# A change to a kernel

A Trainium2 kernel in raw Bass. Each change is traced through the code before it is run; then its result is given, and at the end why.

## The inputs

The reference program's inputs, by name, type and shape:

~~~text
L0_attn_x: float32 [4, 512, 128]
L0_attn_Wq: float32 [128, 128]
L0_attn_bq: float32 [128]
L0_attn_Wk: float32 [128, 128]
L0_attn_bk: float32 [128]
L0_attn_Wv: float32 [128, 128]
L0_attn_bv: float32 [128]
L0_ffn_W_enc: float32 [128, 256]
L0_ffn_b_enc: float32 [256]
L0_ffn_W_s2c: float32 [256, 64]
L0_ffn_b_s2c: float32 [64]
L0_ffn_Wr: float32 [64, 8]
L0_ffn_br: float32 [8]
L0_ffn_W1: float32 [8, 64, 128]
L0_ffn_b1: float32 [8, 128]
L0_ffn_W2: float32 [8, 128, 64]
L0_ffn_b2: float32 [8, 64]
L0_ffn_W_c2s: float32 [64, 256]
L0_ffn_b_c2s: float32 [256]
L0_ffn_W_dec: float32 [256, 128]
L0_ffn_b_dec: float32 [128]
L0_ffn_ln_g: float32 [128]
L0_ffn_ln_b: float32 [128]
~~~

## The kernel

This version passes the check below. Parts that the changes do not touch are left out, as marked.

~~~python
from contextlib import ExitStack
import concourse.bass as bass
from concourse import mybir
ALU = mybir.AluOpType
ACT = mybir.ActivationFunctionType
AX_X = mybir.AxisListType.X
F32 = mybir.dt.float32
F32R = mybir.dt.float32r
BF16 = mybir.dt.bfloat16
U32 = mybir.dt.uint32
P = 128
EPS = 1e-5
# ... lines 13 to 18 left out
):
    B, S, D = x.shape
    H = W_enc.shape[1]
    M = W_s2c.shape[1]
    E = Wr.shape[1]
    EH = W1.shape[2]
    T = S // P
    HC = H // P
    assert D == P and EH == P and M == 64 and E == 8 and T * D == 512 and E * M == 512
    SCALE = float(D) ** -0.5
    R_Q, R_K, R_ENC, R_C2S, R_B1 = 0, 1, 2, 2 + HC, 2 + 2 * HC
    R_S2C = R_B1 + E
    ROWS = R_S2C + 1
    x_dram = x.rearrange("b (p t) d -> b p t d", t=T)
    out_dram = out.rearrange("b (p t) d -> b p t d", t=T)
    with ExitStack() as ctx:
        def sb(name, shape, dt=F32):
            return ctx.enter_context(nc.sbuf_tensor(name, shape, dt))
        def psum(name):
            return ctx.enter_context(nc.psum_tensor(name, [P, 512], F32))
        def sem(name):
            return ctx.enter_context(nc.semaphore(name))
        ident = sb("ident", [P, P])
        ones = sb("ones", [P, P])
        ones_bf = sb("ones_bf", [P, P], BF16)
        expert_no = sb("expert_no", [P, E])
        minus_half = sb("minus_half", [P, T])
        wq = sb("wq", [P, D])
        wk = sb("wk", [P, D])
        wv = sb("wv", [P, D])
        bv_all = sb("bv_all", [P, D])
        bias_rows = sb("bias_rows", [ROWS, P])
        bias_cols = sb("bias_cols", [P, ROWS])
        bias_half = sb("bias_half", [P, 2 * HC])
        bq_scaled = sb("bq_scaled", [P, 1])
        w_enc = sb("w_enc", [P, H])
        w_s2c_raw = sb("w_s2c_raw", [P, HC, M])
        w_s2c = sb("w_s2c", [P, HC, 2, M])
        b_cont = sb("b_cont", [P, 1])
        w_r = sb("w_r", [M, E])
        br_all = sb("br_all", [P, E])
        w1_raw = sb("w1_raw", [P, E, EH])
# ... lines 61 to 67 stand in the diff
        b2_stack = sb("b2_stack", [P, E * M], BF16)
        w_c2s_raw = sb("w_c2s_raw", [P, H])
        w_c2s_hi = sb("w_c2s_hi", [P, H], F32R)
        w_c2s_lo = sb("w_c2s_lo", [P, H], F32R)
        w_dec_raw = sb("w_dec_raw", [P, HC, D])
        w_dec = sb("w_dec", [P, HC, D])
        b_dec_row = sb("b_dec_row", [1, D])
        b_dec_sum = sb("b_dec_sum", [P, D])
        b_dec_rest = sb("b_dec_rest", [P, D])
        b_dec_hi = sb("b_dec_hi", [P, D], BF16)
        b_dec_mid = sb("b_dec_mid", [P, D], BF16)
        b_dec_stack = sb("b_dec_stack", [P, D], BF16)
        g_all = sb("g_all", [P, D])
        b_all = sb("b_all", [P, D])
        x_in = sb("x_in", [P, B, T, D])
        x_mid = sb("x_mid", [P, B, T, D])
        x_out = sb("x_out", [P, B, T, D])
        xn = sb("xn", [P, 2, T, D])
        xnT = sb("xnT", [P, 2, S])
        qT = sb("qT", [P, 2, S])
        kT = sb("kT", [P, 2, S])
# ... lines 89 to 93 left out
        attn = sb("attn", [P, 2, T, D])
        hn = sb("hn", [P, 2, T, D])
# ... lines 96 to 107 left out
        pick1 = sb("pick1", [P, 2, T, E])
        pick2 = sb("pick2", [P, 2, T, E])
# ... lines 110 to 116 stand in the diff
        z = sb("z", [P, 2, T, D])
        zn = sb("zn", [P, 2, T, D])
        LN_X, LN_ATT, LN_MID, LN_DEC, LN_Z = range(5)
        stats = sb("stats", [P, 5, 2, T, 6])
        mean_var = sb("mean_var", [P, 5, 2, T, 2])
# ... lines 122 to 136 stand in the diff
            return ring[product % 3]
        d_x = [sem(f"d_x{b}") for b in range(B)]
        d_qkv = sem("d_qkv")
        d_rows = sem("d_rows")
        d_enc = sem("d_enc")
        d_s2c = sem("d_s2c")
        d_router = sem("d_router")
        d_w1 = sem("d_w1")
        d_w2 = sem("d_w2")
        d_b2 = sem("d_b2")
        d_c2s = sem("d_c2s")
        d_dec = sem("d_dec")
        d_ln = sem("d_ln")
        d_out = sem("d_out")
        g_zero = sem("g_zero")
        g_const = sem("g_const")
        g_s2c = sem("g_s2c")
# ... lines 154 to 159 stand in the diff
        pe_bdec = sem("pe_bdec")
        pe_xnT = sem("pe_xnT")
        pe_q = sem("pe_q")
        pe_k = sem("pe_k")
# ... lines 164 to 177 left out
        a_q = sem("a_q")
        a_k = sem("a_k")
        a_exp = sem("a_exp")
        a_pT = sem("a_pT")
# ... lines 182 to 185 left out
        a_h = sem("a_h")
        a_c2s = sem("a_c2s")
        v_bias = sem("v_bias")
# ... lines 189 to 191 left out
        v_c2s = sem("v_c2s")
        v_b2 = sem("v_b2")
        v_bdec = sem("v_bdec")
        v_stats = [sem(f"v_stats{n}") for n in range(5)]
        v_mv = [sem(f"v_mv{n}") for n in range(5)]
        v_xn = sem("v_xn")
# ... lines 198 to 206 stand in the diff
        v_top = sem("v_top")
        v_topno = sem("v_topno")
        v_diff = sem("v_diff")
        v_gate = sem("v_gate")
        v_gated = sem("v_gated")
        v_moe = sem("v_moe")
        v_mhi = sem("v_mhi")
        v_mparts = sem("v_mparts")
        v_z1 = sem("v_z1")
        v_z = sem("v_z")
        v_zn = sem("v_zn")
        v_out = sem("v_out")
# ... lines 219 to 237 stand in the diff
            sp.wait_ge(d_out, 16 * B)
# ... lines 239 to 275 stand in the diff
            inverse_std(LN_MID, 0)
            for b in range(B):
                if b >= 1:
                    inverse_std(LN_DEC, b - 1)
                    inverse_std(LN_Z, b - 1)
                if b + 2 < B:
                    inverse_std(LN_X, b + 2)
                if b + 1 < B:
                    inverse_std(LN_ATT, b + 1)
                    inverse_std(LN_MID, b + 1)
            inverse_std(LN_DEC, B - 1)
# ... lines 287 to 307 stand in the diff
            def q_out(b):
                act.wait_ge(pe_q, b + 1)
                nc.scalar.activation(qT[:, b % 2], ps_a[:, :], ACT.Identity, bias=bq_scaled[:, :],
                                     scale=SCALE).then_inc(a_q, 1)
            def k_out(b):
                act.wait_ge(pe_k, b + 1)
                nc.scalar.activation(kT[:, b % 2], ps_a[:, :], ACT.Identity,
                                     bias=bias_cols[:, R_K:R_K + 1]).then_inc(a_k, 1)
            def exps(b, t):
                act.wait_ge(v_max, T * b + t + 1)
                nc.scalar.activation(probs[:, b % 2, t], ps_s[t % 2][:, :], ACT.Exp, bias=neg_max[:, b % 2, t:t + 1],
                                     accum_out=prob_sum[:, b % 2, t:t + 1]).then_inc(a_exp, 1)
            def pT_out(b, t):
                act.wait_ge(pe_pT, T * b + t + 1)
                nc.scalar.activation(probsT[:, b % 2, t], ps_t[:, :].rearrange("p (k q) -> p k q", k=T),
                                     ACT.Identity).then_inc(a_pT, 1)
            def hT_out(b):
                act.wait_ge(pe_hT, b + 1)
                nc.scalar.activation(hT[:, b % 2], slot(F_HT)[:, :], ACT.Identity).then_inc(a_hT, 1)
# ... lines 327 to 330 left out
            def cont_out(b):
# ... lines 332 to 334 left out
                nc.scalar.activation(cont[:, b % 2], slot(F_CONT)[:, :], ACT.Identity,
                                     bias=b_cont[:, :]).then_inc(a_cont, 1)
            def second_exp(b):
                act.wait_ge(v_diff, b + 1)
                nc.scalar.activation(e2[:, b % 2], top_diff[:, b % 2], ACT.Exp).then_inc(a_e2, 1)
            def relu(b, e):
                act.wait_ge(pe_h, E * b + e + 1)
                if e == 0 and b >= 1:
                    act.wait_ge(pe_y, T * b)
                nc.scalar.activation(hidden[:, e], slot(F_H + e)[:, :], ACT.Relu,
                                     bias=bias_cols[:, R_B1 + e:R_B1 + e + 1]).then_inc(a_h, 1)
            def spike(b, c):
# ... lines 347 to 407 stand in the diff
                    mm = nc.tensor.transpose(ps_a[:, t * P:(t + 1) * P], xn[:, b % 2, t], ident[:, :])
                mm.then_inc(pe_xnT, 1)
            def project_q(b):
                pe.wait_ge(a_xnT, b + 1)
                if b == 0:
# ... lines 413 to 429 stand in the diff
                                 start=True, stop=True).then_inc(pe_s, 1)
            def turn_probs(b, t):
# ... lines 432 to 437 stand in the diff
                mm.then_inc(pe_pT, 1)
            def attend(b, t):
                pe.wait_ge(a_pT, T * b + t + 1)
# ... lines 441 to 456 stand in the diff
            def encode(b, c):
# ... lines 458 to 471 stand in the diff
                mm.then_inc(pe_cont, 1)
            def route(b):
                pe.wait_ge(a_cont, b + 1)
                if b == 0:
                    pe.wait_ge(d_router, 32)
                for t in range(T):
                    mm = nc.tensor.matmul(slot(F_LOGIT)[:, t * E:(t + 1) * E], cont[0:M, b % 2, t * P:(t + 1) * P],
                                          w_r[:, :], start=True, stop=True)
                mm.then_inc(pe_logit, 1)
            def hidden_units(b, e):
# ... lines 482 to 489 left out
                if e >= 3:
                    pe.wait_ge(a_h, E * b + e - 2)
                nc.tensor.matmul(slot(F_H + e)[:, :], w1_hi[:, e], cont_parts[:, b % 2], start=True, stop=False)
                nc.tensor.matmul(slot(F_H + e)[:, :], w1_lo[:, e], cont_parts[:, b % 2], start=False,
# ... lines 494 to 516 stand in the diff
                if b == 0:
                    pe.wait_ge(v_c2s, 2)
                nc.tensor.matmul(slot(F_C2S + c)[:, :], w_c2s_hi[:, c * P:(c + 1) * P], moe_parts[:, b % 2],
                                 start=True, stop=False)
                nc.tensor.matmul(slot(F_C2S + c)[:, :], w_c2s_lo[:, c * P:(c + 1) * P], moe_parts[:, b % 2],
                                 start=False, stop=True).then_inc(pe_c2s, 1)
# ... lines 523 to 529 stand in the diff
                    for c in range(HC):
# ... lines 531 to 555 stand in the diff
            scores(0, 3)
            project_k(1)
            attend(0, 1)
            turn_probs(0, 2)
            project_v(1)
# ... lines 561 to 613 stand in the diff
                expert_out(b, 3)
                if more2:
                    project_k(m)
# ... lines 617 to 624 stand in the diff
            def statistics(n, b, source):
                for t in range(T):
                    nc.vector.bn_stats(stats[:, n, b % 2, t], source(t)).then_inc(v_stats[n], 1)
# ... lines 628 to 633 stand in the diff
                return rstd[:, n, b % 2, t:t + 1]
            def x_stats(b):
                dve.wait_ge(d_x[b], 16)
                statistics(LN_X, b, lambda t: x_in[:, b, t])
            def x_norm(b):
                dve.wait_ge(g_rstd[LN_X], b + 1)
# ... lines 640 to 648 stand in the diff
                nc.vector.tensor_reduce(neg_max[:, b % 2, t:t + 1], ps_s[t % 2][:, :], AX_X, ALU.max,
                                        negate=True).then_inc(v_max, 1)
            def attn_stats(b):
                dve.wait_ge(a_exp, T * (b + 1))
                nc.vector.scalar_tensor_tensor(eps_term[:, b % 2], prob_sum[:, b % 2], EPS, prob_sum[:, b % 2],
# ... lines 654 to 674 stand in the diff
                dve.wait_ge(v_hi, b + 1)
                nc.vector.tensor_tensor(cont_parts[M:P, b % 2], cont[M:P, b % 2],
                                        cont_parts[M:P, b % 2].bitcast(F32), ALU.subtract).then_inc(v_cont, 1)
            def router_top(b):
                i = b % 2
                dve.wait_ge(pe_logit, b + 1)
                nc.vector.tensor_tensor(logits[:, i], slot(F_LOGIT)[:, 0:T * E].rearrange("p (t e) -> p t e", t=T),
                                        br_all[:, :].unsqueeze(1).to_broadcast([P, T, E]), ALU.add).then_inc(v_logit, 1)
                dve.wait_ge(v_logit, b + 1)
                for t in range(T):
                    nc.vector.max(top[:, i, t], logits[:, i, t]).then_inc(v_top, 1)
                for t in range(T):
                    dve.wait_ge(v_top, T * b + t + 1)
                    nc.vector.max_index(top_no[:, i, t], top[:, i, t], logits[:, i, t]).then_inc(v_topno, 1)
                nc.vector.tensor_tensor(top_diff[:, i], top[:, i, :, 1], top[:, i, :, 0], ALU.subtract).then_inc(v_diff, 1)
            def router_gates(b):
# ... lines 691 to 700 left out
                nc.vector.tensor_scalar(e_sum[:, i], e2[:, i], 1.0, None, ALU.add).then_inc(v_gate, 1)
# ... lines 702 to 704 left out
                nc.vector.tensor_tensor(w_second[:, i], e2[:, i], w_first[:, i], ALU.mult).then_inc(v_gate, 1)
                nc.vector.tensor_tensor(pick1[:, i], pick1[:, i], wide(w_first), ALU.mult).then_inc(v_gate, 1)
                dve.wait_ge(v_gate, count + 5)
                nc.vector.tensor_tensor(pick2[:, i], pick2[:, i], wide(w_second), ALU.mult).then_inc(v_gate, 1)
                dve.wait_ge(v_gate, count + 7)
                nc.vector.tensor_tensor(gate[:, i], pick1[:, i], pick2[:, i], ALU.add).then_inc(v_gate, 2)
            def combine(b, t):
                n = T * b + t
# ... lines 713 to 727 stand in the diff
                dve.wait_ge(v_mhi, b + 1)
                nc.vector.tensor_tensor(moe_parts[M:P, b % 2], slot(F_MT)[M:P, :],
                                        moe_parts[M:P, b % 2].bitcast(F32), ALU.subtract).then_inc(v_mparts, 1)
# ... lines 731 to 738 stand in the diff
            def dec_norm(b):
                dve.wait_ge(g_rstd[LN_DEC], b + 1)
                for t in range(T):
                    dve.wait_ge(v_z1, T * b + t + 1)
                    nc.vector.scalar_tensor_tensor(z[:, b % 2, t], z1[:, b % 2, t], inv(LN_DEC, b, t), b_all[:, :],
                                                   ALU.mult, ALU.add).then_inc(v_z, 1)
# ... lines 745 to 747 left out
            def z_norm(b):
                dve.wait_ge(g_rstd[LN_Z], b + 1)
                for t in range(T):
                    nc.vector.tensor_scalar(zn[:, b % 2, t], z[:, b % 2, t], mean(LN_Z, b, t), inv(LN_Z, b, t),
                                            ALU.subtract, ALU.mult).then_inc(v_zn, 1)
# ... lines 753 to 787 stand in the diff
                nc.vector.tensor_tensor(rest, row, hi, ALU.subtract).then_inc(s, 1)
                dve.wait_ge(s, base + 2)
                nc.vector.tensor_copy(mid, rest).then_inc(s, 1)
                dve.wait_ge(s, base + 3)
# ... lines 792 to 855 stand in the diff
            z_norm(B - 1)
# ... lines 857 to 876 left out
~~~

## The check

Each version is built for the chip and then run in the instruction-level simulator with its race detector on. The run must end, and the outputs must be finite and agree with the reference within bounds. A version can fail by a data race, a semaphore race, a deadlock, NaN or inf, wrong values, a read of memory that it has not written, or a refusal by the build. The simulator fills memory that was never written with NaN and refuses most reads of bytes that still belong to an earlier tile.

## Change 1, to the kernel above

~~~diff
--- before.py
+++ after.py
@@ -61,7 +61,7 @@
         w1_hi = sb("w1_hi", [P, E, EH], F32R)
         w1_lo = sb("w1_lo", [P, E, EH], F32R)
         w2 = sb("w2", [P, E, M])
-        b2_row = sb("b2_row", [P, E * M])
+        b2_all = sb("b2_all", [P, E * M])
         b2_rest = sb("b2_rest", [P, E * M])
         b2_hi = sb("b2_hi", [P, E * M], BF16)
         b2_mid = sb("b2_mid", [P, E * M], BF16)
@@ -110,7 +110,7 @@
         gate = sb("gate", [P, 2, T, E])
         hidden = sb("hidden", [P, E, S])
         gated = sb("gated", [P, 2, E, M])
-        moe = sb("moe", [P, 2, T, 2, M])
+        moe = sb("moe", [P, 2, T, M])
         moe_parts = sb("moe_parts", [P, 2, S], F32R)
         spikes2 = sb("spikes2", [P, 2, HC, S])
         z1 = sb("z1", [P, 2, T, D])
@@ -122,15 +122,19 @@
         eps_term = sb("eps_term", [P, 2, T])
         var_eps = sb("var_eps", [P, 5, 2, T])
         rstd = sb("rstd", [P, 5, 2, T])
+        neg_mean = sb("neg_mean", [P, 5, 2, T])
+        shift = sb("shift", [P, 5, 2, T])
+        warm = sb("warm", [P, 1])
         ps_s = [psum("ps_s0"), psum("ps_s1")]
         ps_t = psum("ps_t")
         ps_a = psum("ps_a")
         ps_o = psum("ps_o")
         ring = [psum("ps_f0"), psum("ps_f1"), psum("ps_f2")]
-        F_HT, F_ENC, F_CONT, F_LOGIT, F_H = 0, 1, 1 + HC, 2 + HC, 3 + HC
+        F_ENC, F_CONT, F_LOGIT, F_H = 0, HC, 1 + HC, 2 + HC
         F_Y = F_H + E
         F_MT = F_Y + T
-        F_C2S = F_MT + 1
+        F_HT = F_MT + 1
+        F_C2S = F_HT + 1
         F_DEC = F_C2S + HC
         assert (F_DEC + 1) % 3 == 0
         def slot(product):
@@ -154,6 +158,13 @@
         g_dec = sem("g_dec")
         g_zero_rows = sem("g_zero_rows")
         g_eps = [sem(f"g_eps{n}") for n in range(5)]
+        g_shift = [sem(f"g_shift{n}") for n in range(5)]
+        g_warm = sem("g_warm")
+        v_negm = [sem(f"v_negm{n}") for n in range(5)]
+        v_k0 = sem("v_k0")
+        a_attn = sem("a_attn")
+        a_hn = sem("a_hn")
+        a_warm = sem("a_warm")
         g_rstd = [sem(f"g_rstd{n}") for n in range(5)]
         pe_bias = sem("pe_bias")
         pe_bcont = sem("pe_bcont")
@@ -198,9 +209,7 @@
         v_v = sem("v_v")
         v_max = sem("v_max")
         v_epst = sem("v_epst")
-        v_attn = sem("v_attn")
         v_mid = sem("v_mid")
-        v_hn = sem("v_hn")
         v_hi = sem("v_hi")
         v_cont = sem("v_cont")
         v_logit = sem("v_logit")
@@ -219,19 +228,37 @@
         block = ctx.enter_context(nc.Block())
         @block.sync
         def _(sp):
-            for b in range(B):
-                sp.dma_start(x_in[:, b], x_dram[b]).then_inc(d_x[b], 16)
-                if b == 0:
-                    sp.dma_start(wk[:, :], Wk).then_inc(d_qkv, 16)
-                    sp.dma_start(wv[:, :], Wv).then_inc(d_qkv, 16)
+            def row(vec, n=1):
+                return vec.rearrange("(a d) -> a d", a=n)
+            sp.dma_start(x_in[:, 0], x_dram[0]).then_inc(d_x[0], 16)
+            sp.dma_start(wq[:, :], Wq).then_inc(d_qkv, 16)
+            sp.dma_start(bias_rows[R_Q:R_Q + 1, :], row(bq)).then_inc(d_rows, 16)
+            sp.dma_start(bias_rows[R_K:R_K + 1, :], row(bk)).then_inc(d_rows, 16)
+            sp.dma_start(wk[:, :], Wk).then_inc(d_qkv, 16)
+            sp.dma_start(bias_rows[R_ENC:R_ENC + HC, :], row(b_enc, HC)).then_inc(d_rows, 16)
+            sp.dma_start(bias_rows[R_C2S:R_C2S + HC, :], row(b_c2s, HC)).then_inc(d_rows, 16)
+            sp.dma_start(bias_rows[R_B1:R_B1 + E, :], b1).then_inc(d_rows, 16)
+            for half in range(2):
+                sp.dma_start(bias_rows[R_S2C:R_S2C + 1, half * M:(half + 1) * M], row(b_s2c)).then_inc(d_rows, 16)
+            sp.dma_start(wv[:, :], Wv).then_inc(d_qkv, 16)
+            sp.dma_start(bv_all[:, :], bv.partition_broadcast(P)).then_inc(d_qkv, 16)
+            sp.dma_start(x_in[:, 1], x_dram[1]).then_inc(d_x[1], 16)
             sp.dma_start(w_s2c_raw[:, :, :], W_s2c.rearrange("(c p) m -> p c m", p=P)).then_inc(d_s2c, 16)
             for half in range(2):
                 sp.dma_start(w1_raw[half * M:(half + 1) * M], W1.rearrange("e m h -> m e h")).then_inc(d_w1, 16)
+            sp.dma_start(w_enc[:, :], W_enc).then_inc(d_enc, 16)
+            sp.dma_start(w_r[:, :], Wr).then_inc(d_router, 16)
+            sp.dma_start(br_all[:, :], br.partition_broadcast(P)).then_inc(d_router, 16)
+            sp.dma_start(b2_all[:, :], b2.rearrange("e m -> (e m)").partition_broadcast(P)).then_inc(d_b2, 16)
             sp.dma_start(w2[:, :, :], W2.rearrange("e h m -> h e m")).then_inc(d_w2, 16)
             sp.dma_start(w_dec_raw[:, :, :], W_dec.rearrange("(c p) d -> p c d", p=P)).then_inc(d_dec, 16)
-            sp.dma_start(b_dec_row[:, :], b_dec.rearrange("(a d) -> a d", a=1)).then_inc(d_dec, 16)
+            sp.dma_start(b_dec_row[:, :], row(b_dec)).then_inc(d_dec, 16)
             for half in range(2):
                 sp.dma_start(w_c2s_raw[half * M:(half + 1) * M], W_c2s).then_inc(d_c2s, 16)
+            sp.dma_start(x_in[:, 2], x_dram[2]).then_inc(d_x[2], 16)
+            sp.dma_start(g_all[:, :], ln_g.partition_broadcast(P)).then_inc(d_ln, 16)
+            sp.dma_start(b_all[:, :], ln_b.partition_broadcast(P)).then_inc(d_ln, 16)
+            sp.dma_start(x_in[:, 3], x_dram[3]).then_inc(d_x[3], 16)
             for b in range(B):
                 sp.wait_ge(v_out, b + 1)
                 sp.dma_start(out_dram[b], x_out[:, b]).then_inc(d_out, 16)
@@ -239,37 +266,39 @@
         @block.gpsimd
         def _(pool):
             nc.gpsimd.memset(ident[:, :], 0.0).then_inc(g_zero, 1)
+            nc.gpsimd.memset(warm[:, :], 0.0).then_inc(g_warm, 1)
             nc.gpsimd.memset(minus_half[:, :], -0.5).then_inc(g_const, 1)
             pool.wait_ge(g_zero, 1)
             nc.gpsimd.affine_select(out=ident[:, :], in_=ident[:, :], compare_op=ALU.not_equal, fill=1.0, base=0,
                                     pattern=[[-1, P]], channel_multiplier=1).then_inc(g_const, 1)
             def inverse_std(n, b):
+                i = b % 2
                 pool.wait_ge(v_mv[n], T * (b + 1))
-                variance = mean_var[:, n, b % 2, :, 1]
+                variance = mean_var[:, n, i, :, 1]
                 if n == LN_ATT:
                     pool.wait_ge(v_epst, b + 1)
-                    nc.gpsimd.tensor_tensor(var_eps[:, n, b % 2], variance, eps_term[:, b % 2], ALU.add).then_inc(
-                        g_eps[n], 1)
+                    nc.gpsimd.tensor_tensor(var_eps[:, n, i], variance, eps_term[:, i], ALU.add).then_inc(g_eps[n], 1)
                 else:
-                    nc.gpsimd.tensor_scalar(var_eps[:, n, b % 2], variance, EPS, None, ALU.add).then_inc(g_eps[n], 1)
+                    nc.gpsimd.tensor_scalar(var_eps[:, n, i], variance, EPS, None, ALU.add).then_inc(g_eps[n], 1)
                 pool.wait_ge(g_eps[n], b + 1)
-                nc.gpsimd.tensor_tensor(rstd[:, n, b % 2], var_eps[:, n, b % 2], minus_half[:, :], ALU.pow).then_inc(
+                nc.gpsimd.tensor_tensor(rstd[:, n, i], var_eps[:, n, i], minus_half[:, :], ALU.pow).then_inc(
                     g_rstd[n], 1)
-            nc.gpsimd.memset(b_dec_stack[:, :], 0.0).then_inc(g_zero_rows, 1)
-            nc.gpsimd.memset(b2_stack[:, :], 0.0).then_inc(g_zero_rows, 1)
-            nc.gpsimd.memset(b2_row[:, :], 0.0).then_inc(g_zero_rows, 1)
-            pool.wait_ge(g_zero_rows, 3)
-            for row in (0, 32, 64):
-                pool.dma_start(b2_row[row:row + 1, :], b2.rearrange("(a e) m -> a (e m)", a=1)).then_inc(d_b2, 16)
+                if n in (LN_ATT, LN_MID):
+                    pool.wait_ge(g_rstd[n], b + 1)
+                    pool.wait_ge(v_negm[n], b + 1)
+                    nc.gpsimd.tensor_tensor(shift[:, n, i], neg_mean[:, n, i], rstd[:, n, i], ALU.mult).then_inc(
+                        g_shift[n], 1)
             inverse_std(LN_X, 0)
             nc.gpsimd.memset(ones[:, :], 1.0).then_inc(g_const, 1)
             nc.gpsimd.memset(ones_bf[:, :], 1.0).then_inc(g_const, 1)
-            for e in range(E):
-                nc.gpsimd.memset(expert_no[:, e:e + 1], float(e)).then_inc(g_const, 1)
+            inverse_std(LN_X, 1)
             pool.wait_ge(d_s2c, 16)
             for half in range(2):
                 nc.gpsimd.tensor_scalar(w_s2c[:, :, half], w_s2c_raw[:, :, :], 0.5, None, ALU.mult).then_inc(g_s2c, 1)
-            inverse_std(LN_X, 1)
+            nc.gpsimd.memset(b_dec_stack[:, :], 0.0).then_inc(g_zero_rows, 1)
+            nc.gpsimd.memset(b2_stack[:, :], 0.0).then_inc(g_zero_rows, 1)
+            for e in range(E):
+                nc.gpsimd.memset(expert_no[:, e:e + 1], float(e)).then_inc(g_const, 1)
             pool.wait_ge(d_dec, 32)
             nc.gpsimd.tensor_scalar(w_dec[:, :, :], w_dec_raw[:, :, :], 0.5, None, ALU.mult).then_inc(g_dec, 1)
             inverse_std(LN_ATT, 0)
@@ -287,21 +316,6 @@
             inverse_std(LN_Z, B - 1)
         @block.scalar
         def _(act):
-            act.dma_start(wq[:, :], Wq).then_inc(d_qkv, 16)
-            for row, vec in ((R_Q, bq), (R_K, bk)):
-                act.dma_start(bias_rows[row:row + 1, :], vec.rearrange("(a d) -> a d", a=1)).then_inc(d_rows, 16)
-            for row, vec in ((R_ENC, b_enc), (R_C2S, b_c2s)):
-                act.dma_start(bias_rows[row:row + HC, :], vec.rearrange("(a d) -> a d", a=HC)).then_inc(d_rows, 16)
-            act.dma_start(bias_rows[R_B1:R_B1 + E, :], b1).then_inc(d_rows, 16)
-            for half in range(2):
-                act.dma_start(bias_rows[R_S2C:R_S2C + 1, half * M:(half + 1) * M],
-                              b_s2c.rearrange("(a d) -> a d", a=1)).then_inc(d_rows, 16)
-            act.dma_start(bv_all[:, :], bv.partition_broadcast(P)).then_inc(d_qkv, 16)
-            act.dma_start(w_enc[:, :], W_enc).then_inc(d_enc, 16)
-            act.dma_start(w_r[:, :], Wr).then_inc(d_router, 16)
-            act.dma_start(br_all[:, :], br.partition_broadcast(P)).then_inc(d_router, 16)
-            act.dma_start(g_all[:, :], ln_g.partition_broadcast(P)).then_inc(d_ln, 16)
-            act.dma_start(b_all[:, :], ln_b.partition_broadcast(P)).then_inc(d_ln, 16)
             def xnT_out(b):
                 act.wait_ge(pe_xnT, b + 1)
                 nc.scalar.activation(xnT[:, b % 2], ps_a[:, :], ACT.Identity).then_inc(a_xnT, 1)
@@ -347,61 +361,89 @@
                 act.wait_ge(pe_c2s, HC * b + c + 1)
                 nc.scalar.activation(spikes2[:, b % 2, c], slot(F_C2S + c)[:, :], ACT.Tanh,
                                      bias=bias_half[:, HC + c:HC + c + 1], scale=0.5).then_inc(a_c2s, 1)
+            def attn_norm(b):
+                act.wait_ge(g_shift[LN_ATT], b + 1)
+                for t in range(T):
+                    nc.scalar.activation(attn[:, b % 2, t], ps_o[:, t * P:(t + 1) * P], ACT.Identity,
+                                         bias=shift[:, LN_ATT, b % 2, t:t + 1],
+                                         scale=rstd[:, LN_ATT, b % 2, t:t + 1]).then_inc(a_attn, 1)
+            def mid_norm(b):
+                act.wait_ge(g_shift[LN_MID], b + 1)
+                for t in range(T):
+                    nc.scalar.activation(hn[:, b % 2, t], x_mid[:, b, t], ACT.Identity,
+                                         bias=shift[:, LN_MID, b % 2, t:t + 1],
+                                         scale=rstd[:, LN_MID, b % 2, t:t + 1]).then_inc(a_hn, 1)
+            act.wait_ge(g_warm, 1)
+            nc.scalar.activation(warm[:, :], warm[:, :], ACT.Exp).then_inc(a_warm, 1)
             xnT_out(0)
             act.wait_ge(v_bias2, 3)
             q_out(0)
-            k_out(0)
+            xnT_out(1)
             exps(0, 0)
-            xnT_out(1)
             pT_out(0, 0)
+            q_out(1)
             exps(0, 1)
-            q_out(1)
             pT_out(0, 1)
             exps(0, 2)
             k_out(1)
             pT_out(0, 2)
             exps(0, 3)
             pT_out(0, 3)
+            exps(1, 0)
+            attn_norm(0)
+            mid_norm(0)
+            hT_out(0)
             for b in range(B):
-                more, more2 = b + 1 < B, b + 2 < B
-                hT_out(b)
+                n, m = b + 1, b + 2
+                more, more2 = n < B, m < B
                 encode(b, 0)
-                if more:
-                    exps(b + 1, 0)
                 encode(b, 1)
+                if more:
+                    exps(n, 1)
                 cont_out(b)
                 if more:
-                    exps(b + 1, 1)
-                    pT_out(b + 1, 0)
+                    pT_out(n, 0)
                 relu(b, 0)
+                if more:
+                    exps(n, 2)
                 relu(b, 1)
+                relu(b, 2)
                 second_exp(b)
-                relu(b, 2)
+                if more:
+                    pT_out(n, 1)
                 relu(b, 3)
                 if more:
-                    exps(b + 1, 2)
-                    pT_out(b + 1, 1)
+                    exps(n, 3)
                 relu(b, 4)
                 relu(b, 5)
                 if more:
-                    exps(b + 1, 3)
+                    pT_out(n, 2)
                 relu(b, 6)
                 relu(b, 7)
                 if more:
-                    pT_out(b + 1, 2)
-                    pT_out(b + 1, 3)
+                    pT_out(n, 3)
                 if more2:
-                    xnT_out(b + 2)
-                    q_out(b + 2)
-                    k_out(b + 2)
+                    xnT_out(m)
+                if more:
+                    attn_norm(n)
+                if more2:
+                    q_out(m)
+                    k_out(m)
+                if more:
+                    mid_norm(n)
+                    hT_out(n)
                 for c in range(HC):
                     spike(b, c)
+                if more2:
+                    exps(m, 0)
         @block.tensor
         def _(pe):
             def turn_x(b):
                 pe.wait_ge(v_xn, T * (b + 1))
                 if b == 0:
                     pe.wait_ge(g_const, 2)
+                elif b == 1:
+                    pe.wait_ge(a_q, 1)
                 else:
                     pe.wait_ge(v_v, b)
                 for t in range(T):
@@ -413,17 +455,23 @@
                     pe.wait_ge(d_qkv, 64)
                 nc.tensor.matmul(ps_a[:, :], wq[:, :], xnT[:, b % 2], start=True, stop=True).then_inc(pe_q, 1)
             def project_k(b):
-                pe.wait_ge(a_q, b + 1)
-                nc.tensor.matmul(ps_a[:, :], wk[:, :], xnT[:, b % 2], start=True, stop=True).then_inc(pe_k, 1)
+                if b >= 1:
+                    pe.wait_ge(a_q, b + 1)
+                nc.tensor.matmul((ps_a if b else ps_s[1])[:, :], wk[:, :], xnT[:, b % 2],
+                                 start=True, stop=True).then_inc(pe_k, 1)
             def project_v(b):
-                pe.wait_ge(a_k, b + 1)
-                for t in range(T):
-                    mm = nc.tensor.matmul(ps_a[:, t * P:(t + 1) * P], xnT[:, b % 2, t * P:(t + 1) * P], wv[:, :],
-                                          start=True, stop=True)
+                if b >= 1:
+                    pe.wait_ge(a_k, b)
+                for t in range(T):
+                    mm = nc.tensor.matmul((ps_a if b else ps_t)[:, t * P:(t + 1) * P],
+                                          xnT[:, b % 2, t * P:(t + 1) * P], wv[:, :], start=True, stop=True)
                 mm.then_inc(pe_v, 1)
             def scores(b, t):
-                if t == 0:
-                    pe.wait_ge(a_k, b + 1)
+                if t == 0 and b == 0:
+                    pe.wait_ge(a_q, 1)
+                    pe.wait_ge(v_k0, 1)
+                elif t == 0:
+                    pe.wait_ge(a_k, b)
                 if T * b + t >= 2:
                     pe.wait_ge(a_exp, T * b + t - 1)
                 nc.tensor.matmul(ps_s[t % 2][:, :], qT[:, b % 2, t * P:(t + 1) * P], kT[:, b % 2],
@@ -432,6 +480,8 @@
                 pe.wait_ge(a_exp, T * b + t + 1)
                 if T * b + t >= 1:
                     pe.wait_ge(a_pT, T * b + t)
+                else:
+                    pe.wait_ge(v_v, 1)
                 for k in range(T):
                     mm = nc.tensor.transpose(ps_t[:, k * P:(k + 1) * P], probs[:, b % 2, t, k * P:(k + 1) * P],
                                              ident[:, :])
@@ -441,16 +491,16 @@
                 if t == 0:
                     pe.wait_ge(v_v, b + 1)
                     if b >= 1:
-                        pe.wait_ge(v_attn, T * b)
+                        pe.wait_ge(a_attn, T * b)
                 for k in range(T):
                     mm = nc.tensor.matmul(ps_o[:, t * P:(t + 1) * P], probsT[:, b % 2, t, k], v[:, b % 2, k],
                                           start=(k == 0), stop=(k == T - 1))
                 if t == T - 1:
                     mm.then_inc(pe_o, 1)
             def turn_h(b):
-                pe.wait_ge(v_hn, T * (b + 1))
+                pe.wait_ge(a_hn, T * (b + 1))
                 if b >= 1:
-                    pe.wait_ge(a_c2s, HC * b - 1)
+                    pe.wait_ge(v_gated, T * b)
                 for t in range(T):
                     mm = nc.tensor.transpose(slot(F_HT)[:, t * P:(t + 1) * P], hn[:, b % 2, t], ident[:, :])
                 mm.then_inc(pe_hT, 1)
@@ -458,14 +508,16 @@
                 pe.wait_ge(a_hT, b + 1)
                 if b == 0:
                     pe.wait_ge(d_enc, 16)
-                elif c == 0:
-                    pe.wait_ge(a_c2s, HC * b)
                 else:
-                    pe.wait_ge(v_z1, T * b)
+                    pe.wait_ge(a_c2s, HC * b - 1 + c)
                 nc.tensor.matmul(slot(F_ENC + c)[:, :], w_enc[:, c * P:(c + 1) * P], hT[:, b % 2],
                                  start=True, stop=True).then_inc(pe_enc, 1)
             def to_cont(b):
                 pe.wait_ge(a_enc, HC * (b + 1))
+                if b == 0:
+                    pe.wait_ge(g_s2c, 2)
+                else:
+                    pe.wait_ge(v_z1, T * b)
                 for c in range(HC):
                     mm = nc.tensor.matmul(slot(F_CONT)[:, :], w_s2c[:, c], spikes[:, b % 2, c],
                                           start=(c == 0), stop=(c == HC - 1))
@@ -494,23 +546,26 @@
                                  stop=True).then_inc(pe_h, 1)
             def expert_out(b, t):
                 if t == 0:
-                    pe.wait_ge(a_h, E * (b + 1))
                     if b == 0:
                         pe.wait_ge(d_w2, 16)
-                        pe.wait_ge(v_b2, 8)
+                        pe.wait_ge(v_b2, 6)
                 if t == T - 1:
                     pe.wait_ge(v_gated, T * b + 1)
+                if t < T - 1:
+                    pe.wait_ge(a_h, E * b + E - 2 + t)
                 y = slot(F_Y + t)
                 nc.tensor.matmul(y[:, :], ones_bf[:, :], b2_stack[:, :], start=True, stop=False)
                 for e in range(E):
+                    if t == 0:
+                        pe.wait_ge(a_h, E * b + e + 1)
                     mm = nc.tensor.matmul(y[:, e * M:(e + 1) * M], hidden[:, e, t * P:(t + 1) * P], w2[:, e],
                                           start=False, stop=(e == E - 1))
                 mm.then_inc(pe_y, 1)
             def turn_moe(b):
-                pe.wait_ge(v_moe, 2 * T * (b + 1))
+                pe.wait_ge(v_moe, T * (b + 1))
                 for t in range(T):
                     mm = nc.tensor.transpose(slot(F_MT)[:, t * P:(t + 1) * P],
-                                             moe[:, b % 2, t].rearrange("p a m -> p (a m)"), ident[:, :])
+                                             moe[:, b % 2, t].unsqueeze(1).to_broadcast([P, 2, M]), ident[:, :])
                 mm.then_inc(pe_moeT, 1)
             def to_spikes(b, c):
                 pe.wait_ge(v_mparts, b + 1)
@@ -523,7 +578,7 @@
             def decode(b):
                 pe.wait_ge(a_c2s, HC * (b + 1))
                 if b == 0:
-                    pe.wait_ge(v_bdec, 9)
+                    pe.wait_ge(v_bdec, 8)
                 for t in range(T):
                     d = slot(F_DEC)[:, t * P:(t + 1) * P]
                     nc.tensor.matmul(d, ones_bf[:, :], b_dec_stack[:, :], start=True, stop=False)
@@ -531,25 +586,24 @@
                         mm = nc.tensor.matmul(d, spikes2[:, b % 2, c, t * P:(t + 1) * P], w_dec[:, c],
                                               start=False, stop=(c == HC - 1))
                 mm.then_inc(pe_dec, 1)
+            turn_x(0)
             pe.wait_ge(d_rows, 16 * 7)
-            pe.wait_ge(g_const, 2)
-            nc.tensor.transpose(ps_t[:, 0:ROWS], bias_rows[:, :], ident[0:ROWS, 0:ROWS]).then_inc(pe_bias, 1)
-            turn_x(0)
+            nc.tensor.transpose(ps_o[:, 0:ROWS], bias_rows[:, :], ident[0:ROWS, 0:ROWS]).then_inc(pe_bias, 1)
             project_q(0)
             project_k(0)
             project_v(0)
+            turn_x(1)
+            scores(0, 0)
+            scores(0, 1)
+            project_q(1)
+            turn_probs(0, 0)
             pe.wait_ge(g_s2c, 2)
             pe.wait_ge(g_const, 4)
+            pe.wait_ge(v_bias, 1)
             for c in range(HC):
                 mm = nc.tensor.matmul(ps_o[:, 0:1], w_s2c[:, c], ones[:, 0:1], start=(c == 0), stop=(c == HC - 1))
             mm.then_inc(pe_bcont, 1)
-            pe.wait_ge(v_bias, 1)
-            scores(0, 0)
-            scores(0, 1)
-            turn_x(1)
-            turn_probs(0, 0)
             scores(0, 2)
-            project_q(1)
             pe.wait_ge(v_bcont, 1)
             attend(0, 0)
             turn_probs(0, 1)
@@ -561,53 +615,55 @@
             attend(0, 2)
             turn_probs(0, 3)
             attend(0, 3)
+            scores(1, 0)
             pe.wait_ge(g_dec, 1)
+            pe.wait_ge(a_pT, T)
             for c in range(HC):
                 nc.tensor.matmul(ps_t[:, 0:D], ones[:, :], w_dec[:, c], start=(c == 0), stop=False)
             nc.tensor.matmul(ps_t[:, 0:D], ones[0:1, :], b_dec_row[:, :], start=False, stop=True).then_inc(pe_bdec, 1)
-            pe.wait_ge(v_bdec, 2)
+            turn_h(0)
             for b in range(B):
                 n, m = b + 1, b + 2
                 more, more2 = n < B, m < B
-                turn_h(b)
-                if more:
-                    scores(n, 0)
                 encode(b, 0)
                 encode(b, 1)
                 if more:
                     scores(n, 1)
                 to_cont(b)
+                if b == 0:
+                    pe.wait_ge(v_bdec, 2)
                 if more:
                     turn_probs(n, 0)
                 route(b)
+                if more:
+                    scores(n, 2)
                 hidden_units(b, 0)
                 hidden_units(b, 1)
                 if more:
                     attend(n, 0)
                 hidden_units(b, 2)
                 if more:
-                    scores(n, 2)
+                    turn_probs(n, 1)
                 hidden_units(b, 3)
                 if more:
-                    turn_probs(n, 1)
+                    scores(n, 3)
                 hidden_units(b, 4)
+                if more:
+                    attend(n, 1)
                 hidden_units(b, 5)
                 if more:
-                    attend(n, 1)
-                    scores(n, 3)
+                    turn_probs(n, 2)
                 hidden_units(b, 6)
                 hidden_units(b, 7)
                 if more:
-                    turn_probs(n, 2)
-                expert_out(b, 0)
-                if more:
                     attend(n, 2)
                     turn_probs(n, 3)
+                expert_out(b, 0)
+                if more:
+                    attend(n, 3)
                 expert_out(b, 1)
                 if more2:
                     turn_x(m)
-                if more:
-                    attend(n, 3)
                 expert_out(b, 2)
                 if more2:
                     project_q(m)
@@ -617,8 +673,12 @@
                 turn_moe(b)
                 if more2:
                     project_v(m)
+                if more:
+                    turn_h(n)
                 for c in range(HC):
                     to_spikes(b, c)
+                if more2:
+                    scores(m, 0)
                 decode(b)
         @block.vector
         def _(dve):
@@ -628,6 +688,10 @@
                 for t in range(T):
                     dve.wait_ge(v_stats[n], T * b + t + 1)
                     nc.vector.bn_aggr(mean_var[:, n, b % 2, t], stats[:, n, b % 2, t]).then_inc(v_mv[n], 1)
+                if n in (LN_ATT, LN_MID):
+                    dve.wait_ge(v_mv[n], T * (b + 1))
+                    nc.vector.tensor_scalar(neg_mean[:, n, b % 2], mean_var[:, n, b % 2, :, 0], -1.0, None,
+                                            ALU.mult).then_inc(v_negm[n], 1)
             def mean(n, b, t):
                 return mean_var[:, n, b % 2, t, 0:1]
             def inv(n, b, t):
@@ -640,9 +704,9 @@
                 for t in range(T):
                     nc.vector.tensor_scalar(xn[:, b % 2, t], x_in[:, b, t], mean(LN_X, b, t), inv(LN_X, b, t),
                                             ALU.subtract, ALU.mult).then_inc(v_xn, 1)
-            def v_out_(b):
+            def add_bv(b):
                 dve.wait_ge(pe_v, b + 1)
-                nc.vector.tensor_tensor(v[:, b % 2], ps_a[:, :].rearrange("p (t d) -> p t d", t=T),
+                nc.vector.tensor_tensor(v[:, b % 2], (ps_a if b else ps_t)[:, :].rearrange("p (t d) -> p t d", t=T),
                                         bv_all[:, :].unsqueeze(1).to_broadcast([P, T, D]), ALU.add).then_inc(v_v, 1)
             def row_max(b, t):
                 dve.wait_ge(pe_s, T * b + t + 1)
@@ -654,21 +718,12 @@
                                                ALU.mult, ALU.mult).then_inc(v_epst, 1)
                 dve.wait_ge(pe_o, b + 1)
                 statistics(LN_ATT, b, lambda t: ps_o[:, t * P:(t + 1) * P])
-            def attn_norm(b):
-                dve.wait_ge(g_rstd[LN_ATT], b + 1)
-                for t in range(T):
-                    nc.vector.tensor_scalar(attn[:, b % 2, t], ps_o[:, t * P:(t + 1) * P], mean(LN_ATT, b, t),
-                                            inv(LN_ATT, b, t), ALU.subtract, ALU.mult).then_inc(v_attn, 1)
-                dve.wait_ge(v_attn, T * (b + 1))
+            def add_attn(b):
+                dve.wait_ge(a_attn, T * (b + 1))
                 nc.vector.tensor_tensor(x_mid[:, b], attn[:, b % 2], x_in[:, b], ALU.add).then_inc(v_mid, 1)
             def mid_stats(b):
                 dve.wait_ge(v_mid, b + 1)
                 statistics(LN_MID, b, lambda t: x_mid[:, b, t])
-            def mid_norm(b):
-                dve.wait_ge(g_rstd[LN_MID], b + 1)
-                for t in range(T):
-                    nc.vector.tensor_scalar(hn[:, b % 2, t], x_mid[:, b, t], mean(LN_MID, b, t), inv(LN_MID, b, t),
-                                            ALU.subtract, ALU.mult).then_inc(v_hn, 1)
             def split_cont(b):
                 dve.wait_ge(a_cont, b + 1)
                 nc.vector.tensor_copy(cont_parts[:, b % 2], cont[:, b % 2]).then_inc(v_hi, 1)
@@ -713,15 +768,13 @@
                 dve.wait_ge(pe_y, n + 1)
                 dve.wait_ge(v_gate, 9 * (b + 1))
                 if n >= 2:
-                    dve.wait_ge(v_moe, 2 * n - 2)
+                    dve.wait_ge(v_moe, n - 1)
                 nc.vector.tensor_tensor(gated[:, n % 2], slot(F_Y + t)[:, :].rearrange("p (e m) -> p e m", e=E),
                                         gate[:, b % 2, t].unsqueeze(2).to_broadcast([P, E, M]),
                                         ALU.mult).then_inc(v_gated, 1)
                 dve.wait_ge(v_gated, n + 1)
-                nc.vector.tensor_reduce(moe[:, b % 2, t, 0], gated[:, n % 2].rearrange("p e m -> p m e"), AX_X,
+                nc.vector.tensor_reduce(moe[:, b % 2, t], gated[:, n % 2].rearrange("p e m -> p m e"), AX_X,
                                         ALU.add).then_inc(v_moe, 1)
-                dve.wait_ge(v_moe, 2 * n + 1)
-                nc.vector.tensor_copy(moe[:, b % 2, t, 1], moe[:, b % 2, t, 0]).then_inc(v_moe, 1)
             def split_moe(b):
                 dve.wait_ge(pe_moeT, b + 1)
                 nc.vector.tensor_copy(moe_parts[:, b % 2], slot(F_MT)[:, :]).then_inc(v_mhi, 1)
@@ -731,8 +784,8 @@
             def dec_stats(b):
                 dve.wait_ge(pe_dec, b + 1)
                 statistics(LN_DEC, b, lambda t: slot(F_DEC)[:, t * P:(t + 1) * P])
-                for t in range(T):
-                    dve.wait_ge(v_mv[LN_DEC], T * b + t + 1)
+                dve.wait_ge(v_mv[LN_DEC], T * (b + 1))
+                for t in range(T):
                     nc.vector.scalar_tensor_tensor(z1[:, b % 2, t], slot(F_DEC)[:, t * P:(t + 1) * P],
                                                    mean(LN_DEC, b, t), g_all[:, :], ALU.subtract,
                                                    ALU.mult).then_inc(v_z1, 1)
@@ -753,35 +806,35 @@
                 dve.wait_ge(v_zn, T * (b + 1))
                 nc.vector.tensor_tensor(x_out[:, b], zn[:, b % 2], x_mid[:, b], ALU.add).then_inc(v_out, 1)
             x_stats(0)
+            x_norm(0)
             dve.wait_ge(pe_bias, 1)
-            nc.vector.tensor_copy(bias_cols[:, :], ps_t[:, 0:ROWS]).then_inc(v_bias, 1)
+            nc.vector.tensor_copy(bias_cols[:, :], ps_o[:, 0:ROWS]).then_inc(v_bias, 1)
             dve.wait_ge(v_bias, 1)
             nc.vector.tensor_scalar(bq_scaled[:, :], bias_cols[:, R_Q:R_Q + 1], SCALE, None, ALU.mult).then_inc(v_bias2, 1)
             nc.vector.tensor_scalar(bias_half[:, 0:HC], bias_cols[:, R_ENC:R_ENC + HC], 0.5, None,
                                     ALU.mult).then_inc(v_bias2, 1)
             nc.vector.tensor_scalar(bias_half[:, HC:2 * HC], bias_cols[:, R_C2S:R_C2S + HC], 0.5, None,
                                     ALU.mult).then_inc(v_bias2, 1)
-            x_norm(0)
             x_stats(1)
-            v_out_(0)
             x_norm(1)
+            dve.wait_ge(pe_k, 1)
+            nc.vector.tensor_scalar(kT[:, 0], ps_s[1][:, :], bias_cols[:, R_K:R_K + 1], None, ALU.add).then_inc(v_k0, 1)
+            add_bv(0)
+            row_max(0, 0)
+            row_max(0, 1)
             dve.wait_ge(pe_bcont, 1)
             nc.vector.tensor_tensor(b_cont[:, :], ps_o[:, 0:1], bias_cols[:, R_S2C:R_S2C + 1], ALU.add).then_inc(
                 v_bcont, 1)
-            row_max(0, 0)
+            row_max(0, 2)
             dve.wait_ge(d_w1, 32)
             nc.vector.tensor_copy(w1_hi[:, :, :], w1_raw[:, :, :]).then_inc(v_w1, 1)
-            row_max(0, 1)
+            row_max(0, 3)
             dve.wait_ge(v_w1, 1)
             nc.vector.tensor_tensor(w1_lo[:, :, :], w1_raw[:, :, :], w1_hi[:, :, :].bitcast(F32),
                                     ALU.subtract).then_inc(v_w1, 1)
-            row_max(0, 2)
-            dve.wait_ge(d_c2s, 32)
-            nc.vector.tensor_copy(w_c2s_hi[:, :], w_c2s_raw[:, :]).then_inc(v_c2s, 1)
-            dve.wait_ge(v_c2s, 1)
-            nc.vector.tensor_tensor(w_c2s_lo[:, :], w_c2s_raw[:, :], w_c2s_hi[:, :].bitcast(F32),
-                                    ALU.subtract).then_inc(v_c2s, 1)
-            row_max(0, 3)
+            add_bv(1)
+            attn_stats(0)
+            row_max(1, 0)
             def split_row(row, rest, hi, mid, stack, s, base):
                 nc.vector.tensor_copy(hi, row).then_inc(s, 1)
                 dve.wait_ge(s, base + 1)
@@ -792,64 +845,60 @@
                 nc.vector.tensor_copy(stack[0:1], hi[0:1]).then_inc(s, 1)
                 nc.vector.tensor_copy(stack[32:33], mid[32:33]).then_inc(s, 1)
                 nc.vector.tensor_tensor(stack[64:65], rest[64:65], mid[64:65], ALU.subtract).then_inc(s, 1)
-            dve.wait_ge(d_b2, 48)
-            dve.wait_ge(g_zero_rows, 3)
-            split_row(b2_row[:, :], b2_rest[:, :], b2_hi[:, :], b2_mid[:, :], b2_stack[:, :], v_b2, 0)
-            v_out_(1)
-            attn_stats(0)
+            add_attn(0)
+            mid_stats(0)
             dve.wait_ge(pe_bdec, 1)
             nc.vector.tensor_copy(b_dec_sum[:, :], ps_t[:, 0:D]).then_inc(v_bdec, 2)
-            attn_norm(0)
-            mid_stats(0)
+            dve.wait_ge(d_b2, 16)
+            dve.wait_ge(g_zero_rows, 2)
+            split_row(b2_all[:, :], b2_rest[:, :], b2_hi[:, :], b2_mid[:, :], b2_stack[:, :], v_b2, 0)
             dve.wait_ge(v_bdec, 2)
             split_row(b_dec_sum[:, :], b_dec_rest[:, :], b_dec_hi[:, :], b_dec_mid[:, :], b_dec_stack[:, :], v_bdec, 2)
-            mid_norm(0)
-            dve.wait_ge(v_b2, 6)
-            dve.wait_ge(v_bdec, 8)
-            dve.wait_ge(d_ln, 32)
-            nc.vector.tensor_copy(b2_rest[0:1, 0:1], b2_row[0:1, 0:1]).then_inc(v_b2, 2)
-            nc.vector.tensor_copy(b_dec_rest[0:1, 0:1], b2_row[0:1, 0:1]).then_inc(v_bdec, 1)
             for b in range(B):
                 n, m = b + 1, b + 2
                 more, more2 = n < B, m < B
+                if b == 1:
+                    dve.wait_ge(d_ln, 32)
                 if b >= 1:
                     dec_stats(b - 1)
                 if more:
-                    row_max(n, 0)
+                    row_max(n, 1)
                 if b >= 1:
                     dec_norm(b - 1)
-                if more:
-                    row_max(n, 1)
+                split_cont(b)
+                if more:
+                    row_max(n, 2)
+                router_top(b)
                 if b >= 1:
                     z_stats(b - 1)
-                split_cont(b)
+                if b == 0:
+                    dve.wait_ge(d_c2s, 32)
+                    dve.wait_ge(g_const, 12)
+                    nc.vector.tensor_copy(w_c2s_hi[:, :], w_c2s_raw[:, :]).then_inc(v_c2s, 1)
+                    dve.wait_ge(v_c2s, 1)
+                    nc.vector.tensor_tensor(w_c2s_lo[:, :], w_c2s_raw[:, :], w_c2s_hi[:, :].bitcast(F32),
+                                            ALU.subtract).then_inc(v_c2s, 1)
+                router_gates(b)
+                if more:
+                    row_max(n, 3)
                 if b >= 1:
                     z_norm(b - 1)
-                router_top(b)
-                if more:
-                    row_max(n, 2)
-                router_gates(b)
                 if more2:
                     x_stats(m)
-                if more:
-                    row_max(n, 3)
-                if more2:
                     x_norm(m)
                 combine(b, 0)
+                if more:
+                    attn_stats(n)
                 combine(b, 1)
                 if more:
-                    attn_stats(n)
+                    add_attn(n)
+                    mid_stats(n)
                 combine(b, 2)
-                if more:
-                    attn_norm(n)
                 combine(b, 3)
-                if more:
-                    mid_stats(n)
                 split_moe(b)
                 if more2:
-                    v_out_(m)
-                if more:
-                    mid_norm(n)
+                    add_bv(m)
+                    row_max(m, 0)
             dec_stats(B - 1)
             dec_norm(B - 1)
             z_stats(B - 1)
~~~

### Trace

1. Hunks in order:
- `b2_row` becomes `b2_all`. `moe` loses its axis of 2. `neg_mean`, `shift` and `warm` are added.
- Ring order is now ENC, CONT, LOGIT, H, Y, MT, HT, C2S, DEC.
- Semaphores `g_shift`, `g_warm`, `v_negm`, `v_k0`, `a_attn`, `a_hn`, `a_warm` appear; `v_attn` and `v_hn` go.
- SP issues all the loads. Pool loses three b2 loads and gains `shift`.
- ACT takes over attn_norm and mid_norm, and its order changes.
- PE: k(0) goes to `ps_s[1]`, v(0) to `ps_t`, the bias transpose to `ps_o`. Waits in turn_h, encode, to_cont, expert_out, turn_moe and decode change, and the order changes.
- DVE: `neg_mean`, k(0) bias, shorter combine, new order, no closing dummy copies.

2. DMA totals. d_qkv: wq, wk, wv, bv = 64, waited as 64. d_rows: bq, bk, b_enc, b_c2s, b1, two halves = 7, waited as 112. d_b2 has one load, waited as 16. d_dec, d_w1, d_c2s, d_ln and d_router have two loads each. Every printed wait takes the full total, so no partial sum can satisfy one. x_in 0 to 3 are each loaded.

3. Ring banks with HC=2 (`HC * b - 1 + c` fits this): ENC 0,1; CONT 2; LOGIT 0; H0..H7 on 1,2,0,1,2,0,1,2; Y0..Y3 on 0,1,2,0; MT 1; HT 2; C2S 0,1; DEC 2. 21 products make the assertion hold. Can any bank be overwritten before it is read?
- ENC0(b) follows C2S0(b-1): `a_c2s` >= 2b-1. ENC1 needs 2b. Both exact.
- CONT follows DEC(b-1): `v_z1` >= 4b. For b=0 it follows HT(0), read before a_enc can reach 2.
- LOGIT follows ENC0, read before a_cont. H0 and H1 follow ENC1 and CONT, also read by then. H2 follows LOGIT; its wait is among the unprinted lines, but the predecessor is the same product as before.

4. Y banks. expert_out(b,0) issues its start matmul after a_h >= 8b+6, so H5 (bank 0) is read. t=1 needs 8b+7 for H6, t=2 needs 8b+8 for H7. t=3 reuses Y0 under `v_gated, T*b+1`. Inside t=0, `hidden[:, e]` waits a_h 8b+e+1 before each read. The early start is sound.

5. MT follows Y1 under v_moe 4(b+1). HT(n) follows Y2(b) under v_gated 4n, which covers combine(b,3). C2S0 follows Y3 and C2S1 follows MT under v_mparts. DEC(b) follows HT(n), read by hT_out(n): decode waits a_c2s 2(b+1), and ACT runs hT_out(n) before the spikes; the Trainium skill's PSUM page calls ScalarE's queue strict FIFO. For the last b, DEC follows Y2 instead, already read.

6. Startup banks. `ps_o`: bias transpose, DVE copy (v_bias 1), bcont after v_bias 1, DVE read (v_bcont 1), attend(0,0) after it. `ps_s[1]`: k(0) is read by DVE (v_k0), and scores(0,0) waits v_k0 before scores(0,1) writes there. `ps_t`: v(0) is read by add_bv(0), and turn_probs(0,0) waits v_v 1. The b_dec sum waits a_pT 4; turn_probs(1,0) comes after `v_bdec, 2`. `ps_a`: turn_x(1) waits a_q 1, enough because k(0) and v(0) left that bank; turn_x(2) waits v_v 2.

7. a_k now counts only from k_out(1). project_v(1) and scores(1,0) want a_k 1, m=2 wants 2, m=3 wants 3. k_out waits pe_k b+1, so pe_k 2 excludes k(0). qT is covered because project_k(b) waits a_q b+1.

8. Startup deadlock check. DVE x_norm(0) needs only Pool LN_X 0; PE turn_x(0), then bias, lets DVE continue. Pool LN_X 1 needs x_stats(1). DVE row_max(0,0), (0,1) need pe_s 1, 2, issued before PE's a_exp wait. ACT exps(0,0), pT_out(0,0), q_out(1), exps(0,1) match PE's project_q(1), turn_probs(0,0). k_out(1) follows exps(0,2), with v_max 3 ahead of DVE's pe_v 2. ACT's exps(1,0) needs v_max 5: DVE reaches row_max(1,0) after attn_stats(0), while PE issues scores(1,0) (a_exp 3) after attend(0,3). Then attn_norm(0), add_attn(0), mid_stats(0), mid_norm(0), turn_h(0). PE's bdec precedes turn_h and DVE's wait for it. No cycle.

9. Trip b=0. scores(1,1) wants a_exp 4; row_max(1,1) gives exps(1,1). cont_out, split_cont, row_max(1,2), router_top follow. Relu 2 needs PE past attend(1,0), a_pT 5, and ACT has issued that. second_exp feeds router_gates, then row_max(1,3) feeds exps(1,3); PE issued scores(1,3) after hidden 3. attend(1,2) wants a_pT 7, produced after relu 5, issued earlier. expert_out(0) wants relu 7, no obstacle. add_attn(1) wants a_attn 8; ACT has xnT_out(2) before it, and PE turn_x(2) needs x_norm(2), which DVE did before combine(0,0). Then v_moe 4, turn_moe, turn_h(1), to_spikes, scores(2,0) with a_exp 7, row_max(2,0), exps(2,0). All progress.

10. Trips 1 to 3. Pool order DEC, Z, X, ATT, MID equals DVE's order dec_stats, z_stats, x_stats, attn_stats, mid_stats. At b=2 the m branches vanish on all engines together; at b=3 the n branches do. The trips finish.

11. New arithmetic. `shift` = -mean·rstd, ACT computes rstd·x + shift: the same normalisation. Pool waits g_rstd and v_negm; DVE waits v_mv 4(b+1) before `neg_mean`, which the Trainium skill's VectorE page demands for a same-engine read. The rewrite of slot b%2 two batches later is behind add_attn (a_attn) or the a_cont chain. mid_norm's x_mid is ordered through v_mid, v_mv, g_shift.

12. Split rows. v_b2 gets 6 increments, waited as 6; v_bdec 2+6 = 8, waited as 8. g_zero_rows has two memsets, waited as 2 before both stacks. `b2_all` is fully written by the broadcast, so b2_hi and the rest hold no NaN. g_const reaches 4+8 = 12, waited before router_gates reads expert_no.

13. combine: for n>=2, v_moe n-1 means reduce n-2 has ended. For n=15 that is 14. `moe` gets 4 increments per batch, matching turn_moe.

14. turn_moe's operand is `unsqueeze(1).to_broadcast([P, 2, M])`: fp32, steps 0 and 1, 128 columns, partition on dim 0. Is a 3-D stationary operand taken? `w_s2c[:, c]` is [P,2,M] in a matmul of the passing kernel. A transpose with that form has no printed twin; the Trainium skill does not say a zero step is barred, and its SBUF page describes step and count per later dim. The result is moe duplicated on both halves, as before. This stays a residual build risk.

15. `warm` is memset, g_warm waited, and Exp runs in place. Nobody waits on a_warm, harmless. d_ln is waited at b=1 before g_all's first read.

16. Weighing: no ordering, count or bank fault was found. The riskiest new access is k(0) in `ps_s[1]` beside scores(0,1), closed by `pe.wait_ge(v_k0, 1)`; after it comes the broadcast transpose of step 14. The forecast is that the version passes.

Verdict before the run: it passes the check (chance of passing: 84 in 100).

### Result

The version was refused by the build.

~~~text
AssertionError: matmul: the stationary operand (lhsT) lowers to [[512, 128], [0, 2], [1, 64]], which must be a [K, M] pattern with exactly one free dimension (got 3 dims including the partition dim); slice or rearrange lhsT so its free dims merge (the compiler back end: "RHS AP can only have one free dimension")
  line 923, in kernel: attention_moe_block(nc, *args)
  line 439, in attention_moe_block: @block.tensor
  line 673, in _: turn_moe(b)
  line 567, in turn_moe: mm = nc.tensor.transpose(slot(F_MT)[:, t * P:(t + 1) * P],
~~~

## Trying a fix

The message gives the stationary operand of turn_moe as [[512, 128], [0, 2], [1, 64]]: a row of 2*T*M = 512 elements, a repeat of step 0 and count 2, then 64 unit steps. The change's `unsqueeze(1).to_broadcast([P, 2, M])` sets this off. Here the two free dimensions merge only if the outer step equals the inner extent, 64; step 0 never does. Step 14 suspected this operand, but its twin `w_s2c[:, c]` is contiguous and merges. A repair can put both copies side by side in `moe`. Two reductions straight from `gated` do so, without the old copy and its wait on the first result. The counts then become two per tile. No other printed stationary operand carries a broadcast.

~~~diff
--- before.py
+++ after.py
@@ -111,5 +111,5 @@
         hidden = sb("hidden", [P, E, S])
         gated = sb("gated", [P, 2, E, M])
-        moe = sb("moe", [P, 2, T, M])
+        moe = sb("moe", [P, 2, T, 2, M])
         moe_parts = sb("moe_parts", [P, 2, S], F32R)
         spikes2 = sb("spikes2", [P, 2, HC, S])
@@ -563,8 +563,8 @@
                 mm.then_inc(pe_y, 1)
             def turn_moe(b):
-                pe.wait_ge(v_moe, T * (b + 1))
+                pe.wait_ge(v_moe, 2 * T * (b + 1))
                 for t in range(T):
                     mm = nc.tensor.transpose(slot(F_MT)[:, t * P:(t + 1) * P],
-                                             moe[:, b % 2, t].unsqueeze(1).to_broadcast([P, 2, M]), ident[:, :])
+                                             moe[:, b % 2, t].rearrange("p a m -> p (a m)"), ident[:, :])
                 mm.then_inc(pe_moeT, 1)
             def to_spikes(b, c):
@@ -769,11 +769,12 @@
                 dve.wait_ge(v_gate, 9 * (b + 1))
                 if n >= 2:
-                    dve.wait_ge(v_moe, n - 1)
+                    dve.wait_ge(v_moe, 2 * n - 2)
                 nc.vector.tensor_tensor(gated[:, n % 2], slot(F_Y + t)[:, :].rearrange("p (e m) -> p e m", e=E),
                                         gate[:, b % 2, t].unsqueeze(2).to_broadcast([P, E, M]),
                                         ALU.mult).then_inc(v_gated, 1)
                 dve.wait_ge(v_gated, n + 1)
-                nc.vector.tensor_reduce(moe[:, b % 2, t], gated[:, n % 2].rearrange("p e m -> p m e"), AX_X,
-                                        ALU.add).then_inc(v_moe, 1)
+                for half in range(2):
+                    nc.vector.tensor_reduce(moe[:, b % 2, t, half], gated[:, n % 2].rearrange("p e m -> p m e"), AX_X,
+                                            ALU.add).then_inc(v_moe, 1)
             def split_moe(b):
                 dve.wait_ge(pe_moeT, b + 1)
~~~

The transpose operand is again 128 contiguous columns, the form that the passing kernel built. Both reductions read `gated` after `v_gated`, write disjoint halves and give 2 * T increments per batch, which turn_moe awaits; `2 * n - 2` covers both readers before `gated` is reused. `moe` grows back by 2 KiB per partition, beside the new small tensors. The build stopped inside the tensor block, so a fault in the vector block or a race could still show, but none was found. Chance of passing: 86 in 100.

The patched version passed the check.

The run confirms that the flat, stored operand builds and that the doubled counts hold in the simulator; it does not test either reduction alone, and the patched version was not run on a chip. The patch cures the fault. It gives up the smaller `moe` and the single DVE write per tile, but keeps the removal of the wait between the two writes. The removed `tensor_copy` would be another place to mend.

## Why change 1 failed

The rule is the build's, as its message states: the stationary operand must have exactly one free dimension, and the input of `nc.tensor.transpose` is that operand. Before the change these lines were protected by a second copy stored in `moe`, so `rearrange("p a m -> p (a m)")` named one contiguous run of 128 elements.

On a chip. The build refuses this version, so no program exists and nothing reaches a chip.

The trace in hindsight. Step 14 reached the exact operand and went wrong in its test. It quoted `w_s2c[:, c]`, `[P, 2, M]`, as evidence that a 3-D stationary operand is taken, as if the shape were what mattered; the steps decide.

The step also wrote "steps 0 and 1, 128 columns" without asking whether they form one pattern. The SBUF page's step and count per later dim describes operands in general; it does not license two free dims for this one. The removed line's explicit `"p a m -> p (a m)"` and the removed `tensor_copy` into `moe[:, b % 2, t, 1]` were hints that a flat, stored operand was wanted.

Step 16 then ranked this below `pe.wait_ge(v_k0, 1)` and forecast a pass. The check found no further fault once the patched version stored both copies.

To carry over. When a change gives the input of a TensorE transpose or the lhsT of a matmul a new view, such as a broadcast in place of a stored duplicate, write out its steps and counts and check that the free dims merge into one; a contiguous 3-D slice that builds is no evidence for a zero-step one.
